# A change to a kernel

A Trainium2 kernel in Tile. Each change is traced through the code before it is run; then its result is given, and at the end why.

## The inputs

From the reference program:

~~~python
kernel_name = 'mk_conv_attn_hybrid_d4_conv_nchw128_5daa79'
~~~

The reference program's inputs, by name, type and shape:

~~~text
x: float32 [4, 128, 48, 48]
L0_conv_ln1_g: float32 [128]
L0_conv_ln1_b: float32 [128]
L0_conv_in_proj_w: float32 [512, 128]
L0_conv_conv_w: float32 [256, 1, 3, 3]
L0_conv_conv_b: float32 [256]
L0_conv_x_proj_w: float32 [4, 40, 256]
L0_conv_dt_w: float32 [4, 256, 8]
L0_conv_dt_b: float32 [4, 256]
L0_conv_A_logs: float32 [4, 256, 16]
L0_conv_Ds: float32 [4, 256]
L0_conv_outn_g: float32 [256]
L0_conv_outn_b: float32 [256]
L0_conv_out_proj_w: float32 [128, 256]
L1_conv_w_off: float32 [27, 128, 3, 3]
L1_conv_b_off: float32 [27]
L1_conv_weight: float32 [128, 128, 3, 3]
L1_conv_gamma: float32 [128]
L1_conv_beta: float32 [128]
L1_conv_run_mean: float32 [128]
L1_conv_run_var: float32 [128]
L2_attn_tok_W: float32 [128, 128]
L2_attn_tok_b: float32 [128]
L2_attn_ln1_g: float32 [8, 128]
L2_attn_ln1_b: float32 [8, 128]
L2_attn_Wq: float32 [8, 128, 128]
L2_attn_bq: float32 [8, 128]
L2_attn_Wk: float32 [8, 128, 128]
L2_attn_bk: float32 [8, 128]
L2_attn_Wv: float32 [8, 128, 128]
L2_attn_bv: float32 [8, 128]
L2_attn_Wo: float32 [8, 128, 128]
L2_attn_bo: float32 [8, 128]
L2_attn_ln2_g: float32 [8, 128]
L2_attn_ln2_b: float32 [8, 128]
L2_attn_W1: float32 [8, 128, 512]
L2_attn_b1: float32 [8, 512]
L2_attn_W2: float32 [8, 512, 128]
L2_attn_b2: float32 [8, 128]
L2_attn_proj: float32 [8, 44, 16]
L2_attn_enc_lin_W: float32 [128, 10]
L2_attn_enc_lin_b: float32 [10]
L2_attn_dec_lin_W: float32 [10, 128]
L2_attn_dec_lin_b: float32 [128]
L2_ffn_gate_w: float32 [64, 128]
L2_ffn_gate_b: float32 [64]
L2_ffn_weight1: float32 [64, 129, 512]
L2_ffn_weight2: float32 [64, 513, 128]
L3_attn_qkv_w: float32 [384, 128]
L3_attn_qkv_b: float32 [384]
L3_attn_out_w: float32 [128, 128]
L3_attn_out_b: float32 [128]
L3_ffn_gate_w: float32 [64, 128]
L3_ffn_gate_b: float32 [64]
L3_ffn_weight1: float32 [64, 129, 512]
L3_ffn_weight2: float32 [64, 513, 128]
~~~

## The kernel

This version passes the check below. Parts that the changes do not touch are left out, as marked.

~~~python
from contextlib import ExitStack
import numpy as np
import concourse.bass as bass
import concourse.tile as tile
from concourse import mybir
from concourse.masks import make_identity
F32 = mybir.dt.float32
I32 = mybir.dt.int32
AF = mybir.ActivationFunctionType
ALU = mybir.AluOpType
AX = mybir.AxisListType
PSUM = bass.MemoryType.PSUM
DRAM = bass.MemoryType.DRAM
P = 128
NB = 4
C = 128
HW = 48
L = HW * HW
NT = L // P
BLK = 384
NBLK = L // BLK
G3 = BLK // P
DI = 256
ND = DI // P
NS = 16
NR = 8
NK = 4
CH = 768
NCH = L // CH
TAPS = 9
TW = HW + 3
TROWS = TW * TW
NOFF = 3 * TAPS
NL = 8
NH2 = 8
DH2 = 16
NF = 44
DFF = 512
LAT = 10
FCH = -(-NH2 * NF // P)
VW = DH2 + 1
EPSF = 1e-4
NE = 64
HID = 512
NHC = HID // P
TOPK = 8
EG = 8
NH3 = 4
# ... lines 49 to 54 stand in the diff
        nc = self.nc
        self.const = ctx.enter_context(tc.tile_pool(name="const", bufs=1))
        self.ident = self.const.tile([P, P], F32, name="ident")
        make_identity(nc, self.ident)
        self.ones_row = self.const.tile([1, P], F32, name="ones_row")
# ... lines 60 to 79 stand in the diff
    cw = load("l0_cw", [P, ND, TAPS])
    cb = load("l0_cb", [P, ND])
    xpT = load("l0_xpT", [P, ND, NK, NR + 2 * NS])
    dtT = load("l0_dtT", [NR, NK, DI])
    dtb = load("l0_dtb", [P, ND, NK])
    A = load("l0_Al", [P, ND, NK, NS])
    Ds = load("l0_Ds", [P, ND, NK])
    og = load("l0_og", [P, ND])
    ob = load("l0_ob", [P, ND])
    opT = load("l0_opT", [P, ND, C])
    woT = load("l1_woT", [P, TAPS, NOFF])
    bo = load("l1_bo", [NOFF, 1])
    nc.scalar.activation(A, A, AF.Exp)
# ... lines 93 to 339 stand in the diff
    ps = ctx.enter_context(tc.tile_pool(name="l1p", bufs=3, space=PSUM))
    po = ctx.enter_context(tc.tile_pool(name="l1o", bufs=2, space=PSUM))
    grid = cp.tile([P, 2, NT, TAPS], F32, name="grid")
    nc.sync.dma_start(grid, io["l1_grid"])
    w = cp.tile([P, TAPS, C], F32, name="w")
    nc.sync.dma_start(w, io["l1_w"])
    def row(name):
        t = cp.tile([P, C], F32, name=name)
        nc.scalar.dma_start(t, io[name].to_broadcast([P, C]))
        return t
    scale, shift, mean, var = (row("l1_" + n) for n in ("gamma", "beta", "mean", "var"))
    nc.vector.tensor_scalar_add(var, var, 1e-5)
    nc.scalar.sqrt(var, var)
    nc.vector.reciprocal(var, var)
    nc.vector.tensor_mul(scale, scale, var)
    nc.vector.tensor_mul(mean, mean, scale)
    nc.vector.tensor_sub(shift, shift, mean)
# ... lines 357 to 363 stand in the diff
        nc.vector.tensor_scalar(pos, pos, -2.0, float(HW), op0=ALU.max, op1=ALU.min)
        ti = sp.tile([P, 2, NT, TAPS], I32, name="ti")
        nc.vector.tensor_copy(ti, pos)
        fl = sp.tile([P, 2, NT, TAPS], F32, name="fl")
        nc.vector.tensor_copy(fl, ti)
        gt = sp.tile([P, 2, NT, TAPS], F32, name="gt")
        nc.vector.tensor_tensor(gt, fl, pos, ALU.is_gt)
        nc.vector.tensor_sub(fl, fl, gt)
        far = sp.tile([P, 2, NT, TAPS], F32, name="far")
        nc.vector.tensor_sub(far, pos, fl)
        near = sp.tile([P, 2, NT, TAPS], F32, name="near")
        nc.vector.tensor_scalar(near, far, -1.0, 1.0, op0=ALU.mult, op1=ALU.add)
        adr = sp.tile([P, NT, TAPS], F32, name="adr")
        nc.vector.tensor_scalar(
            adr, fl[:, 0], float(TW), float(2 * TW + 2 + b * TROWS), op0=ALU.mult, op1=ALU.add
        )
        nc.vector.tensor_add(adr, adr, fl[:, 1])
        idx = sp.tile([P, NT * TAPS], I32, name="idx")
        nc.vector.tensor_copy(idx, adr.rearrange("p t k -> p (t k)"))
        m = sp.tile([P, NT, TAPS], F32, name="m")
        nc.scalar.activation(m, o[:, :, 2 * TAPS :], AF.Sigmoid)
# ... lines 385 to 394 left out
                pt = ps.tile([P, 3, P], F32, name="pt")
# ... lines 396 to 420 left out
def moments(env, pool, src):
# ... lines 422 to 424 left out
    mv = pool.tile([P, n, nc.vector.BN_AGGR_DIM], F32, name="bn_mv", tag="bn_mv")
    for i in range(n):
        nc.vector.bn_stats(out=st[:, i, :], in_=src[:, i, :])
        nc.vector.bn_aggr(out=mv[:, i, :], in_=st[:, i, :])
    rstd = pool.tile([P, n], F32, name="rstd", tag="rstd")
# ... lines 430 to 432 left out
def normed_T(env, sp, ps, src, mean, rstd, i0, out, scale=1.0, bias=None):
    nc = env.nc
    xn = sp.tile([P, G3, C], F32, name="xn", tag="xn")
    for g in range(G3):
        i = i0 + g
        nc.vector.tensor_scalar(
            xn[:, g, :],
            src[:, i, :],
            mean[:, i : i + 1],
            rstd[:, i : i + 1],
            op0=ALU.subtract,
            op1=ALU.mult,
        )
    pt = ps.tile([P, BLK], F32, name="pt", tag="ps")
    for g in range(G3):
        nc.tensor.transpose(pt[:, bass.ts(g, P)], xn[:, g, :], env.ident)
    if bias is None:
        nc.scalar.copy(out, pt)
    else:
        nc.scalar.activation(out, pt, AF.Identity, bias=bias, scale=scale)
def layer2(env, io, T):
    with ExitStack() as ctx:
        _layer2(ctx, env, io, T)
# ... lines 456 to 464 stand in the diff
    nc, tc, ident, ones = env.nc, env.tc, env.ident, env.ones_row
    cp = ctx.enter_context(tc.tile_pool(name="l2c", bufs=1))
    wp = ctx.enter_context(tc.tile_pool(name="l2w", bufs=2))
    bp = ctx.enter_context(tc.tile_pool(name="l2b", bufs=3))
    sp = ctx.enter_context(tc.tile_pool(name="l2s", bufs=2))
    dr = ctx.enter_context(tc.tile_pool(name="l2d", bufs=1, space=DRAM))
    ps = ctx.enter_context(tc.tile_pool(name="l2p", bufs=7, space=PSUM))
    pcp = ctx.enter_context(tc.tile_pool(name="l2pc", bufs=1, space=PSUM))
    def load(name, shape):
        t = cp.tile(shape, F32, name=name, bufs=1)
        nc.sync.dma_start(t, io[name])
        return t
    def psum(*shape):
        return ps.tile(list(shape), F32, name="psum", tag="ps")
    cols = load("l2_cols", [P, NL, NCOL])
    cos = load("l2_cos", [P, L])
    sin = load("l2_sin", [P, L])
# ... lines 482 to 501 left out
    def at(b, j):
        return slice(b * NT + j * G3, b * NT + (j + 1) * G3)
    def stats():
        mv = sp.tile([P, NT, nc.vector.BN_AGGR_DIM], F32, name="mv", bufs=20)
        rstd = sp.tile([P, NT], F32, name="rstd", bufs=20)
        return mv, rstd
    def measure(st, b, j):
        mv, rstd = st
        s6 = sp.tile([P, G3, nc.vector.BN_STATS_DIM], F32, name="s6", bufs=3)
# ... lines 511 to 517 left out
        mv, rstd = st
        xn = sp.tile([P, G3, C], F32, name=name, bufs=1)
# ... lines 520 to 538 left out
        first = stats()
# ... lines 540 to 565 left out
    def prepare(w):
        nc.gpsimd.tensor_scalar_mul(w["proj"], w["proj"], DH2**-0.25)
        w["wv17"] = wp.tile([P, NH2, VW], F32, name="wv17")
        nc.gpsimd.memset(w["wv17"], 0.0)
        nc.gpsimd.tensor_copy(
            w["wv17"][:, :, :DH2], w["wv"].rearrange("p (h d) -> p h d", d=DH2)
        )
        rows = w["rows"]
        pb = psum(1, C)
        nc.tensor.matmul(pb, w["col"](BV), w["wo"], start=True, stop=True)
        nc.vector.tensor_add(rows[:, 0, :], rows[:, 0, :], pb)
        pb = psum(P, 2, C)
        nc.tensor.matmul(pb, ones, rows.rearrange("p r c -> p (r c)"), start=True, stop=True)
        w["bias"] = wp.tile([P, 2, C], F32, name="bias")
        nc.scalar.copy(w["bias"], pb)
    def biased(w, r, b, j):
        hb = h[:, at(b, j), :]
        nc.gpsimd.tensor_add(hb, hb, w["bias"][:, r : r + 1, :].to_broadcast([P, G3, C]))
# ... lines 584 to 590 left out
        sq = sp.tile([P, BLK], F32, name=name + "sq", bufs=1)
        nc.vector.scalar_tensor_tensor(q, pa, b0, cos[:, a], op0=ALU.add, op1=ALU.mult)
        nc.scalar.activation(sq, pa, AF.Square, bias=b0)
# ... lines 594 to 597 left out
        def __init__(self, i, first):
            self.w = weights(i)
            self.latent = i + 1 == NL // 2
            self.next = None
            self.first = first
            self.second = [stats() for b in range(NB)]
            self.image = [{} for b in range(NB)]
            self.block = {}
# ... lines 606 to 622 left out
        pt = psum(P, BLK)
# ... lines 624 to 639 left out
        t0 = j * G3 % (NT // 2)
# ... lines 641 to 669 left out
        s["xb"] = sp.tile([P, P], F32, name="xb")
        nc.vector.tensor_scalar_mul(s["xb"], full, xs)
        s["pc"] = pcp.tile([P, FCH, NH2 * VW], F32, name="pc")
        s["kv"] = sp.tile([P, FCH, NH2 * VW], F32, name="kv")
    def norm_weights(s):
        for half, v in enumerate(s["v"]):
# ... lines 676 to 759 left out
        po = psum(P, BLK)
# ... lines 761 to 765 left out
        pp = psum(P, G3, C)
# ... lines 767 to 779 left out
        pt = psum(P, BLK)
# ... lines 781 to 792 left out
        pp = psum(P, G3, C)
# ... lines 794 to 809 left out
        pt = psum(P, BLK)
# ... lines 811 to 817 left out
        pz = psum(LAT, BLK)
# ... lines 819 to 825 left out
        pp = psum(P, G3, C)
# ... lines 827 to 832 left out
    def do(step, slot):
        i, n = divmod(slot, PERIOD)
        for k in (i, i - 1):
            m = n + (i - k) * PERIOD
            if 0 <= k < NL and m < NBL:
                step(layers[k], m)
    pieces, values = [], []
# ... lines 840 to 852 left out
    with tc.manual_schedule(engines=ORDERED):
# ... lines 854 to 895 left out
    nc, tc, ident = env.nc, env.tc, env.ident
    cp = ctx.enter_context(tc.tile_pool(name=pre + "c", bufs=1))
    wp = ctx.enter_context(tc.tile_pool(name=pre + "w", bufs=2))
    sp = ctx.enter_context(tc.tile_pool(name=pre + "s", bufs=2))
    ps = ctx.enter_context(tc.tile_pool(name=pre + "p", bufs=8, space=PSUM))
    w1_io, w2_io = io[pre + "w1"], io[pre + "w2"]
    npair = NB // 2
    def psum(*shape):
        return ps.tile(list(shape), F32, name="psum", tag="ps")
# ... lines 905 to 926 left out
        mean, rstd = moments(env, sp, Tb)
        half = slice(b % 2 * NE, (b % 2 + 1) * NE)
# ... lines 929 to 954 left out
        total = sp.tile([P, 1], F32, name="total")
        nc.scalar.activation(p, p, AF.Exp, bias=mx, accum_out=total)
# ... lines 957 to 960 left out
        rest = sp.tile([P, L], F32, name="rest", bufs=1)
# ... lines 962 to 1005 left out
        po = psum(P, EG, NB)
# ... lines 1007 to 1017 left out
        pt = psum(P, C)
# ... lines 1019 to 1038 left out
def _layer3(ctx, env, io, T):
    nc, tc, ident = env.nc, env.tc, env.ident
    cp = ctx.enter_context(tc.tile_pool(name="l3c", bufs=1))
    bp = ctx.enter_context(tc.tile_pool(name="l3b", bufs=2))
    sp = ctx.enter_context(tc.tile_pool(name="l3s", bufs=2))
    ps = ctx.enter_context(tc.tile_pool(name="l3p", bufs=1, space=PSUM))
    pa = ctx.enter_context(tc.tile_pool(name="l3a", bufs=1, space=PSUM))
    pb = ctx.enter_context(tc.tile_pool(name="l3x", bufs=2, space=PSUM))
    po = ctx.enter_context(tc.tile_pool(name="l3o", bufs=1, space=PSUM))
# ... lines 1048 to 1061 left out
    spread = [cp.tile([P, G3, P], F32, name=f"spread{i}") for i in range(2)]
    for s in spread:
        nc.gpsimd.memset(s, 0.0)
    def prepare(b):
        Tb = T[:, b * NT : (b + 1) * NT, :]
        mean, rstd = moments(env, sp, Tb)
        q = bp.tile([P, NP3, L], F32, name="q")
        k = bp.tile([P, NP3, L], F32, name="k")
        v = bp.tile([P, NT, NH3, 2 * DH3], F32, name="v")
        nc.gpsimd.memset(v, 1.0)
        for j in range(NBLK):
            at = bass.ts(j, BLK)
            xT = sp.tile([P, BLK], F32, name="xT")
            normed_T(env, sp, ps, Tb, mean, rstd, j * G3, xT)
            for s, dst in enumerate((q, k)):
                for p in range(NP3):
                    pq = ps.tile([P, BLK], F32, name="pq", tag="ps")
                    nc.tensor.matmul(pq, w_qk[:, s, p, :], xT, start=True, stop=True)
                    if s:
                        nc.scalar.activation(
                            dst[:, p, at], pq, AF.Identity, bias=b_qk[:, s, p : p + 1]
                        )
                    else:
                        nc.vector.tensor_scalar(
                            dst[:, p, at],
                            pq,
                            b_qk[:, s, p : p + 1],
                            DH3**-0.5,
                            op0=ALU.add,
                            op1=ALU.mult,
                        )
            pv = ps.tile([P, G3, C], F32, name="pv", tag="ps")
            for g in range(G3):
                nc.tensor.matmul(pv[:, g, :], xT[:, bass.ts(g, P)], w_v, start=True, stop=True)
            nc.scalar.copy(
                v[:, j * G3 : (j + 1) * G3, :, :DH3],
                pv.rearrange("p g (h d) -> p g h d", d=DH3),
            )
        return q, k, v
# ... lines 1101 to 1128 left out
        at = bass.ts(j, BLK)
        nc.vector.tensor_add(q[:, p, at], q[:, p, at], pm)
    def attend(q, k, v, j, p, oT):
        out = po.tile([P, BLK], F32, name="out")
        last = (j + 1) * G3 - 1
        for t in range(last + 1):
# ... lines 1135 to 1148 left out
            if t >= j * G3:
                own = pT[:, :, g0 * P : (g0 + 1) * P]
                nc.gpsimd.affine_select(
# ... lines 1152 to 1156 left out
                    base=0,
                    channel_multiplier=-1,
# ... lines 1159 to 1167 left out
        raw = sp.tile([P, BLK], F32, name="raw")
# ... lines 1169 to 1176 left out
    def project(b, j, oT):
        pp = ps.tile([P, G3, C], F32, name="pp", tag="ps")
        for g in range(G3):
            nc.tensor.matmul(pp[:, g, :], oT[:, bass.ts(g, P)], oT_w, start=True, stop=False)
            nc.tensor.matmul(pp[:, g, :], env.ones_row, o_b, start=False, stop=True)
        i0 = b * NT + j * G3
        nc.vector.tensor_add(T[:, i0 : i0 + G3, :], T[:, i0 : i0 + G3, :], pp)
    for b in range(NB):
        q, k, v = prepare(b)
        steps = [(j, p) for j in range(NBLK) for p in range(NP3)]
        largest(q, k, *steps[0])
        for i, (j, p) in enumerate(steps):
            if i + 1 < len(steps):
                largest(q, k, *steps[i + 1])
            if p == 0:
                oT = sp.tile([P, BLK], F32, name="oT")
            attend(q, k, v, j, p, oT)
            if p == NP3 - 1:
                project(b, j, oT)
def program(tc, io, out):
    with ExitStack() as ctx:
        env = Env(ctx, tc)
# ... lines 1199 to 1211 stand in the diff
        experts(env, io, "f3_", T)
        with tc.tile_pool(name="outs", bufs=3) as sp, tc.tile_pool(
            name="outp", bufs=4, space=PSUM
        ) as ps:
            for b in range(NB):
                for j in range(NBLK):
                    pt = ps.tile([P, BLK], F32, name="pt")
                    for g in range(G3):
                        nc.tensor.transpose(
                            pt[:, bass.ts(g, P)], T[:, b * NT + j * G3 + g, :], env.ident
                        )
                    o = sp.tile([P, BLK], F32, name="o")
                    nc.vector.tensor_copy(o, pt)
                    nc.sync.dma_start(out[b][:, bass.ts(j, BLK)], o)
def positions(dim):
    inv = np.float32(1.0) / np.float32(10000.0) ** (
        np.arange(0, dim, 2, dtype=np.float32) / np.float32(dim)
    )
    s = np.arange(L, dtype=np.float32)[:, None] * inv[None, :].astype(np.float32)
    return np.sin(s), np.cos(s)
def constants():
    n, c = np.arange(L), np.arange(C)
    tap = np.arange(TAPS)
# ... lines 1235 to 1242 left out
    eps = np.zeros((NH2, VW), np.float32)
# ... lines 1244 to 1267 left out
    cols = [l2["ln1_g"], l2["ln1_b"], l2["bq"], swapped(l2["bq"]), l2["bk"], swapped(l2["bk"])]
# ... lines 1269 to 1324 left out
    for pre, name in (("f2_", "L2_ffn_"), ("f3_", "L3_ffn_")):
# ... lines 1326 to 1336 left out
    io = {
        k: nc.dram_tensor(k, v.shape, mybir.dt.from_np(v.dtype), kind="ExternalInput").ap()
        for k, v in arrays.items()
    }
# ... lines 1341 to 1345 left out
~~~

## The check

Each version is built for the chip and then run in the instruction-level simulator with its race detector on. The run must end, and the outputs must be finite and agree with the reference within bounds. A version can fail by a data race, a semaphore race, a deadlock, NaN or inf, wrong values, a read of memory that it has not written, or a refusal by the build. The simulator fills memory that was never written with NaN and refuses most reads of bytes that still belong to an earlier tile. Tile gives a tile its slot at its first write; tiles of one tag take their slots in the order in which the code first writes them, while other ready work may be reordered; a deadlock over slots is found when the kernel is built. The race detector takes semaphore waits and drains, with what follows from them, as order. Queue order serves between TensorE's matmuls and transposes, except in the row-tile case below; on another engine it does not order a compute instruction's write after an earlier compute instruction's read, whatever the distance. It also counts as data races, when nothing orders them, two engines on one PSUM bank and 32-partition quadrant, reads included; two matmuls from different row tiles of one tiling mode into one bank and quadrant; and two Pool instructions in which different Q7 cores both read or both write the same 16 partitions, the cores being counted from each operand's start partition. A wait on an engine's compute instruction covers its earlier compute instructions. Most reads of SBUF or PSUM bytes last written under another tensor's name are refused, padding included.

## Change 1, to the kernel above

~~~diff
--- before.py
+++ after.py
@@ -49,6 +49,9 @@
 DH3 = C // NH3
 NP3 = NH3 // 2
 NEG = -1.0e30
+ORDERED = set(
+    getattr(mybir.EngineType, e) for e in ("PE", "Activation", "DVE", "Pool")
+)
 class Env:
     def __init__(self, ctx, tc):
         self.tc, self.nc = tc, tc.nc
@@ -60,20 +63,27 @@
         nc.vector.memset(self.ones_row, 1.0)
         self.half = self.const.tile([P, NB * NT], F32, name="half")
         nc.vector.memset(self.half, -0.5)
-def layer0(env, dr, io, table, off_tok):
+def layer0(env, dr, io, table, offs):
     with ExitStack() as ctx:
-        _layer0(ctx, env, dr, io, table, off_tok)
-def _layer0(ctx, env, dr, io, table, off_tok):
+        _layer0(ctx, env, dr, io, table, offs)
+PIECES = [
+    (k, c if k < 2 else NCH - 1 - c, c) for k in (0, 2, 1, 3) for c in range(NCH)
+]
+NPI = len(PIECES)
+TPC = CH // P
+def _layer0(ctx, env, dr, io, table, offs):
     nc, tc, ident = env.nc, env.tc, env.ident
     cp = ctx.enter_context(tc.tile_pool(name="l0c", bufs=1))
     wp = ctx.enter_context(tc.tile_pool(name="l0w", bufs=1))
     sp = ctx.enter_context(tc.tile_pool(name="l0s", bufs=2))
-    ps = ctx.enter_context(tc.tile_pool(name="l0p", bufs=4, space=PSUM))
+    ps = ctx.enter_context(tc.tile_pool(name="l0p", bufs=2, space=PSUM))
     py = ctx.enter_context(tc.tile_pool(name="l0y", bufs=1, space=PSUM))
     def load(name, shape):
         t = cp.tile(shape, F32, name=name)
         nc.sync.dma_start(t, io[name])
         return t
+    def psum(*shape):
+        return ps.tile(list(shape), F32, name="ps", tag="ps")
     ln_g = load("l0_ln_g", [P, 1])
     ln_b = load("l0_ln_b", [P, 1])
     ipT = load("l0_ipT", [P, 2 * DI])
@@ -93,247 +103,495 @@
     nc.vector.tensor_scalar_mul(A, A, -1.0)
     dsum = cp.tile([P, ND], F32, name="dsum")
     nc.vector.reduce_sum(dsum, Ds, axis=AX.X)
-    eps = cp.tile([P, 1], F32, name="eps")
-    nc.vector.memset(eps, 1e-5)
-    mean1 = cp.tile([P, P], F32, name="mean1")
-    nc.vector.memset(mean1, 1.0 / C)
-    mean2 = cp.tile([P, P], F32, name="mean2")
-    nc.vector.memset(mean2, 1.0 / DI)
     diag = cp.tile([P, ND, TAPS, P], F32, name="diag")
     for d in range(ND):
         for t in range(TAPS):
             nc.vector.tensor_scalar_mul(diag[:, d, t, :], ident, cw[:, d, t : t + 1])
-    zero = wp.tile([P, NB * TROWS * 4 * C // P // 18], F32, name="zero", tag="ypad")
+    pads = [cp.tile([P, HW + 2, HW + 2], F32, name=f"pad{d}") for d in range(ND)]
+    for pad in pads:
+        nc.gpsimd.memset(pad, 0.0)
+    u_hw = wp.tile([P, ND, L], F32, name="u_hw")
+    u_wh = wp.tile([P, ND, L], F32, name="u_wh")
+    y = wp.tile([P, ND, L], F32, name="y")
+    zero = y.rearrange("p d f -> p (d f)")
     nc.gpsimd.memset(zero, 0.0)
     flat = table.rearrange("r c -> (r c)").rearrange("(p f) -> p f", p=P)
-    for i in range(18):
-        w = zero.shape[1]
-        nc.sync.dma_start(flat[:, i * w : (i + 1) * w], zero)
-    def norm(parts, mean, blk):
-        n = parts.shape[1]
-        mp = ps.tile([P, BLK], F32, name="mp", tag="ps")
-        for d in range(n):
-            nc.tensor.matmul(mp, mean, parts[:, d, :], start=d == 0, stop=d == n - 1)
-        dev = sp.tile([P, n, BLK], F32, name="dev", tag="dev")
-        for d in range(n):
-            nc.vector.tensor_sub(dev[:, d, :], parts[:, d, :], mp)
-        sq = sp.tile([P, n, BLK], F32, name="sq", tag="sq", bufs=1)
-        nc.gpsimd.tensor_mul(sq, dev, dev)
-        vp = ps.tile([P, BLK], F32, name="vp", tag="ps")
-        for d in range(n):
-            nc.tensor.matmul(vp, mean, sq[:, d, :], start=d == 0, stop=d == n - 1)
-        rs = sp.tile([P, BLK], F32, name="rs", tag="rs", bufs=1)
-        nc.scalar.activation(rs, vp, AF.Sqrt, bias=eps)
-        nc.vector.reciprocal(rs, rs)
-        for d in range(n):
-            nc.vector.tensor_mul(dev[:, d, :], dev[:, d, :], rs)
-        return dev
-    for b in range(NB):
-        xb = wp.tile([P, 1, L], F32, name="xb")
-        nc.sync.dma_start(xb[:, 0, :], io["x"][b])
-        xn = wp.tile([P, L], F32, name="xn")
-        xpad = wp.tile([P, ND, HW + 2, HW + 2], F32, name="xpad", tag="ypad")
-        nc.gpsimd.memset(xpad, 0.0)
-        for j in range(NBLK):
-            cols = bass.ts(j, BLK)
-            dev = norm(xb[:, :, cols], mean1, j)
-            nc.scalar.activation(xn[:, cols], dev[:, 0, :], AF.Identity, bias=ln_b, scale=ln_g)
+    for i in range(0, flat.shape[1], ND * L):
+        w = min(ND * L, flat.shape[1] - i)
+        nc.sync.dma_start(flat[:, i : i + w], zero[:, :w])
+    work = py.tile([P, 3, 512], F32, name="work").rearrange("p b f -> p (b f)")
+    b0 = work[:, :CH]
+    turned = work[:, CH:].rearrange("p (i d) -> p i d", d=DI)
+    yp = py.tile([P, ND * CH // 512, 512], F32, name="yp")
+    yp = yp.rearrange("p b f -> p (b f)").rearrange("p (d f) -> p d f", d=ND)
+    bank = [(d * CH + m * P) // 512 for m in range(TPC) for d in range(ND)]
+    def rows_of(pad, j):
+        return pad[:, 1 + 8 * j : 9 + 8 * j, 1 : 1 + HW]
+    def shifted(pad, j, t):
+        return pad[:, 8 * j + t // 3 : 8 * j + t // 3 + 8, t % 3 : t % 3 + HW]
+    def by_row(a):
+        return a.rearrange("p (r w) -> p r w", w=HW)
+    def standardise(x):
+        mv = sp.tile([P, G3, nc.vector.BN_AGGR_DIM], F32, name="mv")
+        s6 = sp.tile([P, G3, nc.vector.BN_STATS_DIM], F32, name="s6")
+        rstd = sp.tile([P, G3], F32, name="rstd")
+        def first():
+            for g in range(G3):
+                nc.vector.bn_stats(out=s6[:, g, :], in_=x[:, g, :])
+                nc.vector.bn_aggr(out=mv[:, g, :], in_=s6[:, g, :])
+            nc.vector.tensor_scalar_add(rstd, mv[:, :, 1], 1e-5)
+            nc.gpsimd.tensor_tensor(rstd, rstd, env.half[:, :G3], ALU.pow)
+        def second():
+            for g in range(G3):
+                nc.vector.tensor_scalar(
+                    x[:, g, :],
+                    x[:, g, :],
+                    mv[:, g, 0:1],
+                    rstd[:, g : g + 1],
+                    op0=ALU.subtract,
+                    op1=ALU.mult,
+                )
+        return first, second
+    class Image:
+        def __init__(self, b):
+            self.b = b
+            self.xn = dr.tile([P, L], F32, name="xn", bufs=2)
+            self.y = dr.tile([P, ND, L], F32, name="yd", bufs=2)
+            self.tok = dr.tile([L, C], F32, name="tok", bufs=2)
+    def before(im, j):
+        cols = bass.ts(j, BLK)
+        t = {}
+        def fetch():
+            t["xb"] = sp.tile([P, BLK], F32, name="xb")
+            nc.sync.dma_start(t["xb"], io["x"][im.b][:, cols])
+        def turn():
+            pt = psum(P, G3, C)
+            for g in range(G3):
+                nc.tensor.transpose(pt[:, g, :], t["xb"][:, bass.ts(g, P)], ident)
+            t["xt"] = sp.tile([P, G3, C], F32, name="xt")
+            nc.scalar.copy(t["xt"], pt)
+            t["first"], t["second"] = standardise(t["xt"])
+        def back():
+            pt = psum(P, BLK)
+            for g in range(G3):
+                nc.tensor.transpose(pt[:, bass.ts(g, P)], t["xt"][:, g, :], ident)
+            t["xn"] = sp.tile([P, BLK], F32, name="xn")
+            nc.scalar.activation(t["xn"], pt, AF.Identity, bias=ln_b, scale=ln_g)
+            nc.sync.dma_start(im.xn[:, cols], t["xn"])
+        def project(d):
+            pp = psum(P, BLK)
+            nc.tensor.matmul(pp, ipT[:, bass.ts(d, P)], t["xn"], start=True, stop=True)
+            nc.vector.tensor_copy(rows_of(pads[d], j), by_row(pp))
+        return [
+            fetch,
+            turn,
+            lambda: t["first"](),
+            lambda: t["second"](),
+            back,
+            lambda: project(0),
+            lambda: project(1),
+        ]
+    def convolve(d, j):
+        t = {}
+        def taps(t0):
+            if t0 == 0:
+                t["pp"] = psum(P, BLK)
+            for tap in range(t0, t0 + 3):
+                nc.tensor.matmul(
+                    t["pp"],
+                    diag[:, d, tap, :],
+                    shifted(pads[d], j, tap),
+                    start=tap == 0,
+                    stop=tap == TAPS - 1,
+                )
+            if t0 == 6:
+                nc.scalar.activation(
+                    u_hw[:, d, bass.ts(j, BLK)], t["pp"], AF.Identity, bias=cb[:, d : d + 1]
+                )
+        return [lambda t0=t0: taps(t0) for t0 in (0, 3, 6)]
+    def activate():
+        for d in range(ND):
+            nc.scalar.activation(u_hw[:, d, :], u_hw[:, d, :], AF.Silu)
+    def columns(d, i):
+        w = slice(i * (CH // HW), (i + 1) * (CH // HW))
+        nc.gpsimd.tensor_copy(
+            u_wh[:, d, bass.ts(i, CH)].rearrange("p (w h) -> p w h", h=HW),
+            u_hw[:, d, :].rearrange("p (h w) -> p w h", w=HW)[:, w, :],
+        )
+    def merged(lists, lag):
+        out = []
+        for t in range(max(i * lag + len(a) for i, a in enumerate(lists))):
+            for i, a in enumerate(lists):
+                if 0 <= t - i * lag < len(a):
+                    out.append(a[t - i * lag])
+        return out
+    def pre(im):
+        steps = merged([before(im, j) for j in range(NBLK)], 3)
+        convs = [s for j in range(NBLK) for d in range(ND) for s in convolve(d, j)]
+        return steps + convs + [activate]
+    class Piece:
+        def __init__(self, im, k, c, ci):
+            self.im, self.k, self.c, self.ci = im, k, c, ci
+            self.at = c * CH
+    def prepare(x, before_it):
+        k, at = x.k, x.at
+        t = {}
+        def u(d, lo, n):
+            return (u_wh if k % 2 else u_hw)[:, d, at + lo : at + lo + n]
+        def project(s):
+            if s == 0:
+                t["xd"] = sp.tile([NR + NS, CH], F32, name="xd", bufs=1)
+            pp = psum(NR + NS, BLK)
             for d in range(ND):
-                pp = ps.tile([P, BLK], F32, name="pp", tag="ps")
                 nc.tensor.matmul(
-                    pp, ipT[:, bass.ts(d, P)], xn[:, cols], start=True, stop=True
-                )
-                nc.scalar.copy(
-                    xpad[:, d, 1 + 8 * j : 9 + 8 * j, 1 : 1 + HW],
-                    pp.rearrange("p (r w) -> p r w", w=HW),
-                )
-        u_hw = wp.tile([P, ND, L], F32, name="u_hw")
-        u_wh = wp.tile([P, ND, L], F32, name="u_wh")
+                    pp,
+                    xpT[:, d, k, : NR + NS],
+                    u(d, s * BLK, BLK),
+                    start=d == 0,
+                    stop=d == ND - 1,
+                )
+            nc.scalar.copy(t["xd"][:, bass.ts(s, BLK)], pp)
+            if s == CH // BLK - 1:
+                x.rows = dr.tile([NS, CH], F32, name="rows", bufs=2)
+                nc.sync.dma_start(x.rows, t["xd"][NR:, :])
+        def tokens(m0):
+            if m0 == 0:
+                t["pp"] = psum(P, TPC, 2 * NS)
+            for m in range(m0, m0 + TPC // 2):
+                for d in range(ND):
+                    nc.tensor.matmul(
+                        t["pp"][:, m, :],
+                        u(d, m * P, P),
+                        xpT[:, d, k, NR:],
+                        start=d == 0,
+                        stop=d == ND - 1,
+                    )
+            if m0:
+                x.bc = sp.tile([P, TPC, 2 * NS], F32, name="bct")
+                nc.vector.tensor_copy(x.bc, t["pp"])
+        def raw(s, d):
+            if s == 0 and d == 0:
+                x.delta = sp.tile([P, ND, CH], F32, name="delta")
+                t["e"] = sp.tile([P, ND, CH], F32, name="e", bufs=1)
+            sub = bass.ts(s, BLK)
+            pp = psum(P, BLK)
+            nc.tensor.matmul(
+                pp, dtT[:, k, bass.ts(d, P)], t["xd"][:NR, sub], start=True, stop=True
+            )
+            bias = dtb[:, d, k : k + 1]
+            nc.scalar.activation(t["e"][:, d, sub], pp, AF.Abs, bias=bias)
+            nc.vector.tensor_scalar(x.delta[:, d, sub], pp, bias, 0.0, op0=ALU.add, op1=ALU.max)
+        def exps(d):
+            nc.scalar.activation(t["e"][:, d, :], t["e"][:, d, :], AF.Exp, scale=-1.0)
+        def rest(d):
+            r = sp.tile([P, CH], F32, name=f"du{d}", bufs=1 + d)
+            t["r", d] = r
+            nc.vector.tensor_scalar(r, t["e"][:, d, :], 1.0, -1.0, op0=ALU.add, op1=ALU.add)
+            nc.vector.scalar_tensor_tensor(
+                r, r, -1.0, t["e"][:, d, :], op0=ALU.mult, op1=ALU.add
+            )
+        def log():
+            nc.scalar.activation(t["e"], t["e"], AF.Ln, bias=1.0)
+        def total(d):
+            dl = x.delta[:, d, :]
+            nc.vector.tensor_add(dl, dl, t["e"][:, d, :])
+            nc.vector.tensor_add(dl, dl, t["r", d])
+        def inputs(d):
+            nc.vector.tensor_mul(t["r", d], x.delta[:, d, :], u(d, 0, CH))
+            if d:
+                x.du1 = t["r", d]
+        def turn(m0):
+            if m0 == 0:
+                x.duT = sp.tile([P, TPC, P], F32, name="duT")
+            pt = psum(P, TPC // 2, P)
+            for m in range(TPC // 2):
+                nc.tensor.transpose(pt[:, m, :], t["r", 0][:, bass.ts(m0 + m, P)], ident)
+            nc.scalar.copy(x.duT[:, m0 : m0 + TPC // 2, :], pt)
+        def carry():
+            x.last = x.at0 = None
+            x.before = before_it if x.ci else None
+            if x.ci < NCH - 1:
+                x.carry = sp.tile([P, ND, NS], F32, name="carry")
+        steps = [lambda s=s: project(s) for s in range(CH // BLK)]
+        steps += [lambda s=s, d=d: raw(s, d) for s in range(CH // BLK) for d in range(ND)]
+        steps += [lambda: exps(0), lambda: exps(1), lambda: tokens(0), lambda: rest(0)]
+        steps += [lambda: tokens(TPC // 2), lambda: rest(1), log, carry]
+        steps += [lambda: total(0), lambda: inputs(0), lambda: total(1), lambda: turn(0)]
+        steps += [lambda: inputs(1), lambda: turn(TPC // 2)]
+        return steps
+    def spread(x, n):
+        x.dB = x.__dict__.get("dB", {})
+        x.dB[n] = sp.tile([P, TPC, P], F32, name="dB")
+        nc.gpsimd.affine_select(
+            out=x.dB[n],
+            in_=x.bc[:, :, n : n + 1].to_broadcast([P, TPC, P]),
+            pattern=[[0, TPC], [1, P]],
+            compare_op=ALU.is_equal,
+            fill=0.0,
+            base=0,
+            channel_multiplier=-1,
+        )
+        x.rB = x.__dict__.get("rB", {})
+        x.rB[n] = sp.tile([P, CH], F32, name="rB", bufs=3)
+        nc.sync.dma_start(x.rB[n], x.rows[n : n + 1, :].to_broadcast([P, CH]))
+    def decay(x, n, d):
+        dA = sp.tile([P, CH], F32, name=f"dA{d}")
+        x.__dict__.setdefault("dA", {})[n, d] = dA
+        nc.scalar.activation(dA, x.delta[:, d, :], AF.Exp, scale=A[:, d, x.k, n : n + 1])
+    def times_b(x, n):
+        for m in range(TPC):
+            nc.tensor.matmul(
+                b0[:, bass.ts(m, P)], x.duT[:, m, :], x.dB[n][:, m, :], start=True, stop=True
+            )
+        del x.dB[n]
+    def scan(x, n, d):
+        if d == 0:
+            h = sp.tile([P, ND, CH], F32, name="h")
+            x.__dict__.setdefault("h", {})[n] = h
+            nc.vector.tensor_mul(h[:, 1, :], x.du1, x.rB.pop(n))
+        h = x.h[n]
+        out, b, da = h[:, d, :], h[:, 1, :] if d else b0, x.dA.pop((n, d))
+        if x.k >= 2:
+            out, b, da = out[:, ::-1], b[:, ::-1], da[:, ::-1]
+        nc.vector.tensor_tensor_scan(
+            out,
+            da,
+            b,
+            initial=0.0 if x.before is None else x.before.carry[:, d, n : n + 1],
+            op0=ALU.mult,
+            op1=ALU.add,
+        )
+    def keep(x, n):
+        if x.ci < NCH - 1:
+            end = CH - 1 if x.k < 2 else 0
+            nc.gpsimd.tensor_copy(x.carry[:, :, n : n + 1], x.h[n][:, :, end : end + 1])
+    def turn(x, n, m):
+        tt = turned[:, m % 3, :]
         for d in range(ND):
-            for j in range(NBLK):
-                pp = ps.tile([P, BLK], F32, name="pc", tag="ps")
-                for t in range(TAPS):
-                    nc.tensor.matmul(
-                        pp,
-                        diag[:, d, t, :],
-                        xpad[:, d, 8 * j + t // 3 : 8 * j + t // 3 + 8, t % 3 : t % 3 + HW],
-                        start=t == 0,
-                        stop=t == TAPS - 1,
+            nc.tensor.transpose(tt[:, bass.ts(d, P)], x.h[n][:, d, bass.ts(m, P)], ident)
+        hs = sp.tile([P, DI], F32, name="hs", bufs=6)
+        x.__dict__.setdefault("hs", {})[n, m] = hs
+        nc.scalar.activation(hs, tt, AF.Copy, scale=x.bc[:, m, NS + n : NS + n + 1])
+    def back(x, n, m):
+        hs = x.hs.pop((n, m))
+        for d in range(ND):
+            i = m * ND + d
+            nc.tensor.matmul(
+                yp[:, d, bass.ts(m, P)],
+                hs[:, bass.ts(d, P)],
+                ident,
+                is_transpose=True,
+                start=n == 0 and bank[i] not in bank[:i],
+                stop=n == NS - 1 and bank[i] not in bank[i + 1 :],
+            )
+        if m == TPC - 1:
+            del x.h[n]
+    def collect(x):
+        for d in range(ND):
+            if x.k % 2:
+                w0 = x.c * (CH // HW)
+                dst = y[:, d, :].rearrange("p (h w) -> p w h", w=HW)
+                dst = dst[:, w0 : w0 + CH // HW, :]
+                src = yp[:, d, :].rearrange("p (w h) -> p w h", h=HW)
+            else:
+                dst, src = y[:, d, x.at : x.at + CH], yp[:, d, :]
+            if x.k == 0:
+                nc.vector.scalar_tensor_tensor(
+                    dst,
+                    u_hw[:, d, x.at : x.at + CH],
+                    dsum[:, d : d + 1],
+                    src,
+                    op0=ALU.mult,
+                    op1=ALU.add,
+                )
+            else:
+                nc.vector.tensor_add(dst, dst, src)
+        if (x.k, x.c, x.ci) == PIECES[-1]:
+            nc.sync.dma_start(x.im.y, y)
+    def after(im, j):
+        cols = bass.ts(j, BLK)
+        t = {}
+        def fetch():
+            t["yb"] = sp.tile([P, ND, BLK], F32, name="yb", bufs=1)
+            nc.sync.dma_start(t["yb"], im.y[:, :, cols])
+            t["xn"] = sp.tile([P, BLK], F32, name="xn")
+            nc.sync.dma_start(t["xn"], im.xn[:, cols])
+            t["xb"] = sp.tile([P, BLK], F32, name="xb")
+            nc.sync.dma_start(t["xb"], io["x"][im.b][:, cols])
+        def turn_y(g0, g1):
+            if g0 == 0:
+                t["yt"] = sp.tile([P, G3, DI], F32, name="yt", bufs=1)
+            pt = psum(P, g1 - g0, DI)
+            for g in range(g0, g1):
+                for d in range(ND):
+                    nc.tensor.transpose(
+                        pt[:, g - g0, bass.ts(d, P)], t["yb"][:, d, bass.ts(g, P)], ident
                     )
-                nc.scalar.activation(
-                    u_hw[:, d, bass.ts(j, BLK)], pp, AF.Silu, bias=cb[:, d : d + 1]
-                )
-            nc.gpsimd.tensor_copy(
-                u_wh[:, d, :].rearrange("p (w h) -> p w h", h=HW),
-                u_hw[:, d, :].rearrange("p (h w) -> p w h", w=HW),
+            nc.scalar.copy(t["yt"][:, g0:g1, :], pt)
+            if g1 == G3:
+                t["first"], t["second"] = standardise(t["yt"])
+        def back_y(d):
+            if d == 0:
+                t["yn"] = sp.tile([P, ND, BLK], F32, name="yn", bufs=1)
+            pt = psum(P, BLK)
+            for g in range(G3):
+                nc.tensor.transpose(pt[:, bass.ts(g, P)], t["yt"][:, g, bass.ts(d, P)], ident)
+            nc.scalar.activation(
+                t["yn"][:, d, :],
+                pt,
+                AF.Identity,
+                bias=ob[:, d : d + 1],
+                scale=og[:, d : d + 1],
             )
-        y = wp.tile([P, ND, L], F32, name="y", tag="ypad")
+        def gate():
+            t["z"] = sp.tile([P, ND, BLK], F32, name="z", bufs=1)
+            pz = [psum(P, BLK) for d in range(ND)]
+            for d in range(ND):
+                nc.tensor.matmul(
+                    pz[d], ipT[:, DI + d * P : DI + (d + 1) * P], t["xn"], start=True, stop=True
+                )
+            for d in range(ND):
+                nc.scalar.activation(t["z"][:, d, :], pz[d], AF.Silu)
+        def gated():
+            nc.vector.tensor_mul(t["yn"], t["yn"], t["z"])
+        def project():
+            po = psum(P, BLK)
+            for d in range(ND):
+                nc.tensor.matmul(
+                    po, opT[:, d, :], t["yn"][:, d, :], start=d == 0, stop=d == ND - 1
+                )
+            nc.vector.tensor_add(t["xb"], t["xb"], po)
+            nc.gpsimd.tensor_copy(rows_of(pads[0], j), by_row(t["xb"]))
+        def to_table():
+            pt = psum(P, G3, P)
+            for g in range(G3):
+                nc.tensor.transpose(pt[:, g, :], t["xb"][:, bass.ts(g, P)], ident)
+            xt = sp.tile([P, G3, C], F32, name="xt")
+            nc.scalar.copy(xt, pt)
+            nc.sync.dma_start(im.tok[cols, :].rearrange("(g p) c -> p g c", p=P), xt)
+            if j == NBLK - 1:
+                tb = table[im.b * TROWS : (im.b + 1) * TROWS, :].rearrange(
+                    "(y x) (q c) -> y x q c", x=TW, c=C
+                )
+                for q in range(4):
+                    y0, x0 = 2 - q // 2, 2 - q % 2
+                    nc.sync.dma_start(
+                        tb[y0 : y0 + HW, x0 : x0 + HW, q, :],
+                        im.tok.rearrange("(y x) c -> y x c", x=HW),
+                    )
+        return [
+            fetch,
+            lambda: turn_y(0, 2),
+            lambda: turn_y(2, 3),
+            lambda: t["first"](),
+            lambda: t["second"](),
+            lambda: back_y(0),
+            lambda: back_y(1),
+            gate,
+            gated,
+            project,
+            to_table,
+        ]
+    def offsets(im, j):
+        t = {}
+        def taps(t0):
+            if t0 == 0:
+                t["pf"] = psum(NOFF, BLK)
+            for tap in range(t0, t0 + 3):
+                nc.tensor.matmul(
+                    t["pf"],
+                    woT[:, tap, :],
+                    shifted(pads[0], j, tap),
+                    start=tap == 0,
+                    stop=tap == TAPS - 1,
+                )
+            if t0 == 6:
+                t["fo"] = sp.tile([NOFF, BLK], F32, name="fo", bufs=1)
+                nc.scalar.activation(t["fo"], t["pf"], AF.Identity, bias=bo)
+        def turn():
+            pt = psum(P, G3, NOFF)
+            for g in range(G3):
+                nc.tensor.transpose(pt[:, g, :], t["fo"][:, bass.ts(g, P)], ident[:NOFF, :NOFF])
+            ft = sp.tile([P, G3, NOFF], F32, name="ft")
+            nc.vector.tensor_copy(ft, pt)
+            i0 = im.b * NT + j * G3
+            nc.sync.dma_start(offs[:, i0 : i0 + G3, :], ft)
+        return [lambda t0=t0: taps(t0) for t0 in (0, 3, 6)] + [turn]
+    def post(im):
+        return merged([after(im, j) for j in range(NBLK)], 11) + [
+            s for j in range(NBLK) for s in offsets(im, j)
+        ]
+    images = [Image(b) for b in range(NB)]
+    pieces = [Piece(images[b], *p) for b in range(NB) for p in PIECES]
+    def step_of(g):
+        return (pieces[g // NS], g % NS) if 0 <= g < len(pieces) * NS else None
+    def do(part, g, *rest):
+        if step_of(g):
+            part(*step_of(g), *rest)
+    with tc.manual_schedule(engines=ORDERED):
+        for s in pre(images[0]) + prepare(pieces[0], None):
+            s()
+        do(spread, 0)
+        do(spread, 1)
+        do(decay, 0, 0)
+        do(decay, 0, 1)
+        do(times_b, 0)
+        urgent, others, pending = [], [], []
+        def fill(both):
+            if urgent:
+                urgent.pop(0)()
+            if others and (both or not urgent):
+                others.pop(0)()
         for d in range(ND):
-            nc.vector.tensor_scalar_mul(y[:, d, :], u_hw[:, d, :], dsum[:, d : d + 1])
-        for k in range(NK):
-            u = u_wh if k % 2 else u_hw
-            carry = None
-            for ci in range(NCH):
-                c = ci if k < 2 else NCH - 1 - ci
-                at = c * CH
-                xd = sp.tile([NR + 2 * NS, CH], F32, name="xd")
-                delta = sp.tile([P, ND, CH], F32, name="delta")
-                for s in range(CH // BLK):
-                    sub = bass.ts(s, BLK)
-                    pp = ps.tile([P, BLK], F32, name="pd", tag="ps")
-                    for d in range(ND):
-                        nc.tensor.matmul(
-                            pp[: NR + 2 * NS, :],
-                            xpT[:, d, k, :],
-                            u[:, d, at + s * BLK : at + (s + 1) * BLK],
-                            start=d == 0,
-                            stop=d == ND - 1,
-                        )
-                    nc.scalar.copy(xd[:, sub], pp[: NR + 2 * NS, :])
-                rows = dr.tile([2 * NS, CH], F32, name="rows", bufs=2)
-                nc.sync.dma_start(rows, xd[NR:, :])
-                for s in range(CH // BLK):
-                    sub = bass.ts(s, BLK)
-                    for d in range(ND):
-                        pp = ps.tile([P, BLK], F32, name="pt", tag="ps")
-                        nc.tensor.matmul(
-                            pp, dtT[:, k, bass.ts(d, P)], xd[:NR, sub], start=True, stop=True
-                        )
-                        bias = dtb[:, d, k : k + 1]
-                        e = sp.tile([P, BLK], F32, name="e", tag="e")
-                        nc.scalar.activation(e, pp, AF.Abs, bias=bias)
-                        nc.scalar.activation(e, e, AF.Exp, scale=-1.0)
-                        dl = delta[:, d, sub]
-                        nc.vector.tensor_scalar(dl, pp, bias, 0.0, op0=ALU.add, op1=ALU.max)
-                        r = sp.tile([P, BLK], F32, name="r", tag="r")
-                        nc.vector.tensor_scalar(r, e, 1.0, -1.0, op0=ALU.add, op1=ALU.add)
-                        nc.gpsimd.tensor_sub(r, e, r)
-                        nc.scalar.activation(e, e, AF.Ln, bias=1.0)
-                        nc.gpsimd.tensor_add(e, e, r)
-                        nc.vector.tensor_add(dl, dl, e)
-                du = sp.tile([P, ND, CH], F32, name="du")
-                nc.gpsimd.tensor_mul(du, delta, u[:, :, at : at + CH])
-                yp = py.tile([P, ND, CH // BLK, 512], F32, name="yp")
-                last = CH - 1 if k < 2 else 0
-                new_carry = None
-                if ci < NCH - 1:
-                    new_carry = sp.tile([P, ND, NS], F32, name="carry")
-                for n in range(NS):
-                    bc = sp.tile([P, 2, CH], F32, name="bc")
-                    nc.sync.dma_start(
-                        bc,
-                        rows.rearrange("(two n) f -> n two f", two=2)[n : n + 1].to_broadcast(
-                            [P, 2, CH]
-                        ),
-                    )
-                    dA = sp.tile([P, ND, CH], F32, name="dA")
-                    for d in range(ND):
-                        nc.scalar.activation(
-                            dA[:, d, :], delta[:, d, :], AF.Exp, scale=A[:, d, k, n : n + 1]
-                        )
-                    h = sp.tile([P, ND, CH], F32, name="h", bufs=4)
-                    nc.vector.tensor_mul(h, du, bc[:, 0:1, :].to_broadcast([P, ND, CH]))
-                    for d in range(ND):
-                        ha, da = h[:, d, :], dA[:, d, :]
-                        if k >= 2:
-                            ha, da = ha[:, ::-1], da[:, ::-1]
-                        nc.vector.tensor_tensor_scan(
-                            ha,
-                            da,
-                            ha,
-                            initial=0.0 if carry is None else carry[:, d, n : n + 1],
-                            op0=ALU.mult,
-                            op1=ALU.add,
-                        )
-                    if ci < NCH - 1:
-                        nc.scalar.copy(new_carry[:, :, n : n + 1], h[:, :, last : last + 1])
-                    nc.vector.tensor_mul(h, h, bc[:, 1:2, :].to_broadcast([P, ND, CH]))
-                    for d in range(ND):
-                        for s in range(CH // BLK):
-                            nc.tensor.matmul(
-                                yp[:, d, s, :BLK],
-                                ident,
-                                h[:, d, bass.ts(s, BLK)],
-                                start=n == 0,
-                                stop=n == NS - 1,
-                            )
-                carry = new_carry
-                for d in range(ND):
-                    if k % 2:
-                        w0 = c * (CH // HW)
-                        dst = y[:, d, :].rearrange("p (h w) -> p w h", w=HW)
-                        dst = dst[:, w0 : w0 + CH // HW, :].rearrange(
-                            "p (s w) h -> p s w h", s=CH // BLK
-                        )
-                        src = yp[:, d, :, :BLK].rearrange("p s (w h) -> p s w h", h=HW)
-                    else:
-                        dst = y[:, d, at : at + CH].rearrange("p (s f) -> p s f", f=BLK)
-                        src = yp[:, d, :, :BLK]
-                    nc.vector.tensor_add(dst, dst, src)
-        xpad1 = wp.tile([P, HW + 2, HW + 2], F32, name="xpad1")
-        nc.gpsimd.memset(xpad1, 0.0)
-        tok = dr.tile([L, C], F32, name="tok", bufs=2)
-        for j in range(NBLK):
-            cols = bass.ts(j, BLK)
-            yn = norm(y[:, :, cols], mean2, j)
-            po = ps.tile([P, BLK], F32, name="po", tag="ps")
-            for d in range(ND):
-                nc.scalar.activation(
-                    yn[:, d, :],
-                    yn[:, d, :],
-                    AF.Identity,
-                    bias=ob[:, d : d + 1],
-                    scale=og[:, d : d + 1],
-                )
-                pz = ps.tile([P, BLK], F32, name="pz", tag="ps")
-                nc.tensor.matmul(
-                    pz, ipT[:, DI + d * P : DI + (d + 1) * P], xn[:, cols], start=True, stop=True
-                )
-                z = sp.tile([P, BLK], F32, name="z", tag="e")
-                nc.scalar.activation(z, pz, AF.Silu)
-                nc.vector.tensor_mul(yn[:, d, :], yn[:, d, :], z)
-            for d in range(ND):
-                nc.tensor.matmul(po, opT[:, d, :], yn[:, d, :], start=d == 0, stop=d == ND - 1)
-            nc.vector.tensor_add(xb[:, 0, cols], xb[:, 0, cols], po)
-            nc.gpsimd.tensor_copy(
-                xpad1[:, 1 + 8 * j : 9 + 8 * j, 1 : 1 + HW],
-                xb[:, 0, cols].rearrange("p (r w) -> p r w", w=HW),
-            )
-            pt = ps.tile([P, G3, P], F32, name="ptr", tag="ps")
-            for g in range(G3):
-                nc.tensor.transpose(pt[:, g, :], xb[:, 0, (j * G3 + g) * P : (j * G3 + g + 1) * P], ident)
-            xt = sp.tile([P, G3, P], F32, name="xt", tag="r")
-            nc.scalar.copy(xt, pt)
-            nc.scalar.dma_start(tok[cols, :].rearrange("(g p) c -> p g c", p=P), xt)
-        tb = table[b * TROWS : (b + 1) * TROWS, :].rearrange(
-            "(y x) (q c) -> y x q c", x=TW, c=C
-        )
-        for q in range(4):
-            y0, x0 = 2 - q // 2, 2 - q % 2
-            nc.scalar.dma_start(
-                tb[y0 : y0 + HW, x0 : x0 + HW, q, :], tok.rearrange("(y x) c -> y x c", x=HW)
-            )
-        for j in range(NBLK):
-            pf = ps.tile([P, BLK], F32, name="pf", tag="ps")
-            for t in range(TAPS):
-                nc.tensor.matmul(
-                    pf[:NOFF, :],
-                    woT[:, t, :],
-                    xpad1[:, 8 * j + t // 3 : 8 * j + t // 3 + 8, t % 3 : t % 3 + HW],
-                    start=t == 0,
-                    stop=t == TAPS - 1,
-                )
-            fo = sp.tile([NOFF, BLK], F32, name="fo", tag="e")
-            nc.scalar.activation(fo, pf[:NOFF, :], AF.Identity, bias=bo)
-            pt = ps.tile([P, G3, NOFF], F32, name="pft", tag="ps")
-            for g in range(G3):
-                nc.tensor.transpose(pt[:, g, :], fo[:, bass.ts(g, P)], ident[:NOFF, :NOFF])
-            i0 = b * NT + j * G3
-            nc.vector.tensor_copy(off_tok[:, i0 : i0 + G3, :], pt)
-def layer1(env, io, table, off, T):
+            for j in range(NCH):
+                columns(d, j)
+        for g in range(len(pieces) * NS + 1):
+            i, n = divmod(g, NS)
+            last = i + 1 >= len(pieces)
+            if n == 0 and not last:
+                b, p = divmod(i, NPI)
+                if p == 0 and b:
+                    pending = post(images[b - 1])
+                if p == NPI // 2 and b + 1 < NB:
+                    while others:
+                        others.pop(0)()
+                    others += pre(images[b + 1])
+                if p == NPI - 1:
+                    while others:
+                        others.pop(0)()
+                urgent += prepare(pieces[i + 1], pieces[i])
+            fill(n % 2)
+            do(spread, g + 2)
+            do(scan, g, 0)
+            do(scan, g, 1)
+            do(keep, g)
+            for m in range(3):
+                do(turn, g - 1, m)
+            do(decay, g + 1, 0)
+            fill(True)
+            for m in range(3):
+                do(back, g - 1, m)
+                do(turn, g - 1, m + 3)
+            do(times_b, g + 1)
+            do(decay, g + 1, 1)
+            for m in range(3, TPC):
+                do(back, g - 1, m)
+            if n == 0 and i:
+                collect(pieces[i - 1])
+                if pending:
+                    others += pending
+                    others += [lambda d=d, j=j: columns(d, j) for j in range(NCH) for d in range(ND)]
+                pending = []
+            fill(True)
+            if n == NS - 4:
+                while urgent:
+                    urgent.pop(0)()
+        for s in post(images[-1]):
+            s()
+def layer1(env, io, table, offs, T):
     with ExitStack() as ctx:
-        _layer1(ctx, env, io, table, off, T)
-def _layer1(ctx, env, io, table, off, T):
+        _layer1(ctx, env, io, table, offs, T)
+def _layer1(ctx, env, io, table, offs, T):
     nc, tc, ident = env.nc, env.tc, env.ident
     cp = ctx.enter_context(tc.tile_pool(name="l1c", bufs=1))
     sp = ctx.enter_context(tc.tile_pool(name="l1s", bufs=2))
@@ -357,7 +615,8 @@
     for t in range(TAPS):
         nc.vector.tensor_mul(w[:, t, :], w[:, t, :], scale)
     for b in range(NB):
-        o = off[:, b * NT : (b + 1) * NT, :]
+        o = sp.tile([P, NT, NOFF], F32, name="o")
+        nc.sync.dma_start(o, offs[:, b * NT : (b + 1) * NT, :])
         pos = sp.tile([P, 2, NT, TAPS], F32, name="pos")
         for a in range(2):
             nc.vector.tensor_add(pos[:, a], o[:, :, a * TAPS : (a + 1) * TAPS], grid[:, a])
@@ -456,9 +715,6 @@
 NBL = NB * NBLK
 LAG = 9
 PERIOD = 39
-ORDERED = set(
-    getattr(mybir.EngineType, e) for e in ("PE", "Activation", "DVE", "Pool")
-)
 LN1G, LN1B, BQ, BQS, BK, BKS, BV, LN2G, LN2B, B1 = range(10)
 NCOL = B1 + DFF // P
 def _layer2(ctx, env, io, T):
@@ -1199,13 +1455,12 @@
         nc = tc.nc
         with ExitStack() as conv:
             dr = conv.enter_context(tc.tile_pool(name="dr", bufs=1, space=DRAM))
-            op = conv.enter_context(tc.tile_pool(name="off", bufs=1, side="right"))
             table = dr.tile([NB * TROWS, 4 * C], F32, name="table")
-            off = op.tile([P, NB * NT, NOFF], F32, name="off")
-            layer0(env, dr, io, table, off)
+            offs = dr.tile([P, NB * NT, NOFF], F32, name="offs")
+            layer0(env, dr, io, table, offs)
             state = ctx.enter_context(tc.tile_pool(name="state", bufs=1))
             T = state.tile([P, NB * NT, C], F32, name="T")
-            layer1(env, io, table, off, T)
+            layer1(env, io, table, offs, T)
         layer2(env, io, T)
         experts(env, io, "f2_", T)
         layer3(env, io, T)
~~~

### Trace

1. The hunks in order.
 - `ORDERED` moves up the module, above `Env`.
 - `layer0` is rewritten. PSUM pools are `l0p` bufs=2 and `l0y` holding `work` [P,3,512] and `yp` [P,3,512]. New work tags include `du0`, `du1`, `dB`, `rB`, `dA0`, `dA1`, `hs`, `duT` and `bct`. DRAM tags are `xn`, `yd`, `tok` and `rows`. Issue is by hand under `manual_schedule`.
 - `layer1` loads `o` from DRAM `offs`.
 - The old `ORDERED` goes.
 - `program` swaps the SBUF `off` for the DRAM `offs`.

2. PSUM space: `yp` has ND*CH//512 = 3 banks, `work` has 3 and `ps` has 2, so 8 of 8. The largest `psum` tile is (P, 2, DI) = 512 fp32, exactly one bank.

3. SBUF space per partition. `cp`: diag 9216, pads 20000, ipT 2048, dtT 4096 and small ones, about 39.6 kB. `wp`: 3*18432 = 55296. `sp`: delta 12288, h 12288, dA 12288, rB 9216, e, dB, duT, du1 and hs 6144 each, du0 and xd 3072 each, yb/yt/yn/z 12288, xb/xt/xn 9216, the rest about 4300, so about 108.8 kB. With const 1.3 kB the sum is about 205.0 kB against about 208 KiB. It fits with about 7.8 KiB left.

4. Zeroing the table: the flat width is 4*2601*4 = 41616. Steps of 4608 give nine full pieces and a last one of 144. `zero` is `y`, memset before the DMAs. The first `collect` into `y` is a tracked write after those reads.

5. Bits in `yp`. Bank by (m,d): m0 → 0,1; m1 → 0,1; m2 → 0,2; m3 → 0,2; m4 → 1,2; m5 → 1,2. `start` falls on i=0, 1 and 5 at n=0, the first write of each bank. `back` issues m = 0..5 in order, so later columns find clear bits and overwrite; n>0 adds. Does a transpose accumulate? The Trainium skill's PSUM page says that only 1- and 2-byte transposes never accumulate, and that an fp32 one sets its bits. These are fp32 throughout. It does not state the fp32 add outright, which leaves a little doubt.

6. `work`: `b0` is columns 0..767 (banks 0 and 1). `turned` slot 0 is 768..1023 (bank 1), slots 1 and 2 are bank 2. Does a transpose into slot 0 meet the scan's DVE read of `b0` in bank 1? Both are one tensor, and same-bank pairs of two engines within a tensor are serialised. Every matmul into `work` is a single start=True write, so cleared bits lose no sum.

7. The mathematics. `times_b` computes duT.T @ diag(B) = du*B laid out [channel, token]. `turn` gives [token, channel] times C from `bc[:, m, NS+n]`. `back` turns it again. D is added once, at k == 0, through `dsum`. For k >= 2 the chunk order is reversed and `keep` takes column 0.

8. Slots per step g. `spread(g+2)` runs before `scan(g)`: rB g, g+1 and g+2 are live, bufs=3. dB[g] was used in the last trip, so g+1 and g+2 are live, bufs=2. dA(g+1,·) comes after scan(g). h holds g and g-1. hs peaks at four of six. No surplus tile waits on a later instruction.

9. Slots per piece. `delta`, `du1`, `duT`, `bct` and `rows` hold pieces i and i+1. Old `bct` is last read by `turn(g-1)` at n=0; the new one is written at n=3. `carry` i is read while i+1 is written, bufs=2. `du0`, `e` and `xd` live only inside one `prepare`.

10. Can the two `ps` slots deadlock? `tokens(0)` holds one until `tokens(3)`. `gate` asks for two in a row, so a `gate` between them would hold PE until ACT has read the first. The urgent list is: project 0-1, raw 2-5, exps 6-7, tokens(0) 8, rest(0) 9, tokens(3) 10, to 19. Fill number 3n withholds the other list at n = 0, 2, 4 and 6.
 - In piece p=0 the post list is appended after fill 1, so fill 2 pops post 0, fills 3-5 pop 1-3, fill 7 pops 4, fill 8 pops 5 (`back_y(0)`), fill 9 pops 6 (`back_y(1)`). Fill 10 issues tokens(3) with its copy, and only then post 7, `gate`.
 - p=0 pops 43. In p=1 fills 8 and 9 pop 49 and 50, again 5 and 6 modulo 11, and `gate` is 51 at fill 10.
 - In p=2 fills 8 and 9 pop 93 and 94, which are `columns`.

 The order holds, by one step. `back_y` reuses the one free slot after its ACT read.

11. Convolution taps hold one slot over three steps while urgent work uses the other. In p=7, fills 8 and 9 pop pre 50 and 51: taps(6), which frees the slot, then a new taps(0). With tokens' tile that is two. Offsets behave alike.

12. Is `u_hw` overwritten too early? Next-image `pre` starts at p=6. `u_hw` was last used by the prepare of p=5 and by `collect` of k=0, both issued earlier. `pre` has 79 steps and ends in p=7, before the prepare of the next image's first piece. `u_wh` is rewritten in p=2 of the next image, after k=3 was prepared; the 96 post and column steps end there, before k=1 is prepared in p=5.

13. `pads[0]` carries `post` in p=0..2 and `pre` from p=6, always tracked and never interleaved. Borders stay zero, since `rows_of` writes the interior only.

14. DRAM: image b's `y` is written in the last `collect`, before the pending post's `fetch` is appended. `xn`: image b+2 writes after b's reads in post. `offs` is fully written, 6 blocks for each of 4 images, before layer1 reads it.

15. `merged(before, 3)`: back(j) at t=4 and turn(j+1) at t=4 follow in that order; `mv`, `rstd` and `xn` never exceed two.

16. Operands: Pool touches only SBUF; each DVE instruction has at most one PSUM input. `AF.Copy` with a per-partition scale is an ordinary pointer operand.

17. Weighed: the riskiest accesses are `gate`'s second PSUM tile, closed by step 10, and the accumulating fp32 transpose into `yp`, supported by step 5. No fault is found, so a pass is forecast.

Verdict before the run: it passes the check (chance of passing: 77 in 100).

### Result

The version passed the check.

## Why change 1 passed

A near version produced NaN or inf:

~~~text
NonfiniteError: yd_159 has 98304 nan elements, 100%
~~~

From that version to this one (the hunks that bear on the fault; 5 others are left out):

~~~diff
--- before.py
+++ after.py
@@ -539,5 +537,5 @@
         do(decay, 0, 1)
         do(times_b, 0)
-        urgent, others = [], []
+        urgent, others, pending = [], [], []
         def fill(both):
             if urgent:
@@ -551,5 +552,5 @@
                 b, p = divmod(i, NPI)
                 if p == 0 and b:
-                    others += post(images[b - 1])
+                    pending = post(images[b - 1])
                 if p == NPI // 2 and b + 1 < NB:
                     while others:
@@ -578,4 +579,8 @@
             if n == 0 and i:
                 collect(pieces[i - 1])
+                if pending:
+                    others += pending
+                    others += [lambda d=d, j=j: columns(d, j) for j in range(NCH) for d in range(ND)]
+                pending = []
             fill(True)
             if n == NS - 4:
~~~

The delicate place is the hand-over of image b-1's `y` at the image boundary. Its last piece is collected one trip late, at n == 0 of the next image's first piece, and only there does `nc.sync.dma_start(x.im.y, y)` write `yd`.

In this version `pending = post(images[b - 1])` only holds the steps. `others += pending` stands after `collect(pieces[i - 1])`, so fill 2 is the first that can issue `fetch`.

The near version wrote `others += post(images[b - 1])` at the top of the trip. `fill(n % 2)` withheld it, because urgent steps remained, but the next `fill(True)`, still before `collect`, issued `fetch`. Its `nc.sync.dma_start(t["yb"], im.y[:, :, cols])` takes 128*2*384 = 98304 elements, the count in the message. All are NaN because nothing had written that tile.

Dependency tracking orders a read after writes already issued; it cannot wait for one the code issues later. That reading follows from code order and the message, with the check's rule that unwritten memory holds NaN. The message names the tile, not the instruction, so the fetch is identified by its count and by the changed lines.

On a chip. No chip run of this version is shown, and a pass in the simulator leaves that open.

The trace in hindsight. The forecast was right. Step 14 decided it: `y` is written in the last `collect` "before the pending post's fetch is appended". Step 17 named other accesses as riskiest, so the place that broke nearby got only one clause.

Step 8 is false at "hs peaks at four of six": three turns precede the first `back`, and each `back` pops one before `turn` adds one, so the peak is three.

Steps 5 and 6 rested partly on a guess about fp32 transposes: that they accumulate in `yp`, and that plain ones start afresh in `work`. The pass settles the first doubt for the simulator only. The recounts in steps 3, 10, 11 and 12 hold: 205.0 kB, 43 pops, `gate` at 51, 79 and 96 steps.

To carry over. In a hand-ordered software pipeline whose last result is collected one trip late, check that the consumer's steps enter the work queue only after the line that issues the write, counting every fill call between them.
